# A change to a kernel

A Trainium2 kernel in Tile. Each change is traced through the code before it is run; then its result is given, and at the end why.

## The inputs

From the reference program:

~~~python
kernel_name = 'mk_seq_postln_d1_jaxref_r8_a663a2'
~~~

The reference program's inputs, by name, type and shape:

~~~text
L0_attn_x: float32 [1, 2048, 256]
L0_attn_Wq: float32 [256, 256]
L0_attn_Wkv_down: float32 [256, 64]
L0_attn_Wk_up: float32 [64, 256]
L0_attn_Wv_up: float32 [64, 256]
L0_ffn_gate_w: float32 [16, 256]
L0_ffn_w1: float32 [16, 176, 256]
L0_ffn_w2: float32 [16, 256, 176]
L0_ffn_w3: float32 [16, 176, 256]
L0_ffn_sw1: float32 [352, 256]
L0_ffn_sw2: float32 [256, 352]
L0_ffn_sw3: float32 [352, 256]
~~~

## The kernel

This version passes the check below. Parts that the changes do not touch are left out, as marked.

~~~python
from contextlib import ExitStack
import numpy as np
import concourse.bass as bass
import concourse.tile as tile
from concourse import mybir
from concourse._compat import with_exitstack
from concourse.masks import make_identity
F32 = mybir.dt.float32
I32 = mybir.dt.int32
AF = mybir.ActivationFunctionType
ALU = mybir.AluOpType
AX = mybir.AxisListType
PSUM = bass.MemoryType.PSUM
P = 128
S, E = 2048, 256
H, HD, LAT = 16, 16, 64
NOPE, RD = 4, 12
G = 4
PAD = 32
LOW = HD + NOPE
ONE = HD
CH = 512
NCH = S // CH
NEXP, INTER, SHARED = 16, 176, 352
NF = NEXP * INTER
FTOT = NF + SHARED
HK = INTER // 2
# ... lines 28 to 36 stand in the diff
NEG = -1.0e30
@with_exitstack
def block_kernel(
    ctx: ExitStack,
    tc: tile.TileContext,
    x: bass.AP,
    wq: bass.AP,
    wkd: bass.AP,
    wk: bass.AP,
    wv: bass.AP,
    rope: bass.AP,
    gate: bass.AP,
    w1: bass.AP,
    w3: bass.AP,
    w2: bass.AP,
    out: bass.AP,
):
    nc = tc.nc
    const = ctx.enter_context(tc.tile_pool(name="const", bufs=1))
    ident = const.tile([P, P], F32, tag="ident", name="ident")
    make_identity(nc, ident)
    qmask = const.tile([P, CH], F32, tag="qmask", name="qmask")
    nc.gpsimd.memset(qmask, 0.0)
    nc.gpsimd.affine_select(
        out=qmask, in_=qmask, pattern=[[-1, CH]], base=CH - P, channel_multiplier=1,
        compare_op=ALU.is_ge, fill=NEG,
    )
    eps = const.tile([P, 1], F32, tag="eps", name="eps")
    nc.gpsimd.memset(eps, EPS)
    gw = const.tile([P, 2, NEXP], F32, tag="gw", name="gw")
    rank = const.tile([P, NEXP], F32, tag="rank", name="rank")
    nc.gpsimd.iota(
        rank, pattern=[[-1, NEXP]], base=NEXP, channel_multiplier=0,
# ... lines 70 to 83 stand in the diff
    nc.gpsimd.affine_select(
        out=before, in_=before, pattern=[[1, P]], base=0, channel_multiplier=-1,
        compare_op=ALU.is_gt, fill=0.0,
    )
    ones = const.tile([P, P], F32, tag="ones", name="ones")
# ... lines 89 to 95 stand in the diff
        room, pattern=[[S, NEXP]], base=0, channel_multiplier=0,
        allow_small_or_imprecise_dtypes=True,
    )
# ... lines 99 to 104 stand in the diff
        pe(nc.tensor.matmul, *args, **kw)
    def transpose(*args):
        pe(nc.tensor.transpose, *args)
    def inverse_root(var, n, name):
        def tile_(tag, dtype=F32):
            return rt.tile([P, n], dtype, tag=f"{tag}{n}", name=f"{tag}_{name}")
        v, guess, y = tile_("nv"), tile_("ng", I32), tile_("ny", I32)
        nc.vector.tensor_scalar(v, var, EPS, None, ALU.add)
        nc.vector.tensor_scalar(guess, v.bitcast(I32), 1, None, ALU.logical_shift_right)
        nc.vector.tensor_scalar(y, guess, -1.0, float(0x5F3759DF), ALU.mult, ALU.add)
        y = y.bitcast(F32)
        for i in range(3):
            a, b = tile_(f"na{i}"), tile_(f"nb{i}")
            nc.vector.scalar_tensor_tensor(a, y, -0.5, y, ALU.mult, ALU.mult)
            nc.vector.tensor_tensor(a, a, v, ALU.mult)
            nc.vector.scalar_tensor_tensor(b, a, 1.5, y, ALU.add, ALU.mult)
            y = b
        return y
    x1T = xT
    def normed(c):
# ... lines 125 to 131 stand in the diff
        for k in range(2):
            pt = bank(f"pt1_{c}_{k}")
            for t in range(4):
                transpose(pt[:, t * P : (t + 1) * P], xr[c][:, t, k * P : (k + 1) * P], ident)
            nc.vector.tensor_copy(x1T[c][:, k, :], pt)
    def choose(c, bank):
        lg = bank(f"lg{c}")[:, : 4 * NEXP].rearrange("p (t n) -> p t n", n=NEXP)
        for t in range(4):
            for k in range(2):
                matmul(
                    lg[:, t, :], lhsT=x1T[c][:, k, t * P : (t + 1) * P], rhs=gw[:, k, :],
                    start=(k == 0), stop=(k == 1),
                )
        def small(tag, last=NEXP):
            return rt.tile([P, 4, last], F32, tag=tag, name=f"{tag}_{c}")
        def wide(a):
            return a.to_broadcast([P, 4, NEXP])
        ranks = rank.unsqueeze(1).to_broadcast([P, 4, NEXP])
        top = small("top", 1)
        nc.vector.tensor_reduce(top[:, :, 0], lg, AX.X, ALU.max)
        pr = small("pr")
        nc.vector.tensor_tensor(pr, lg, wide(top), ALU.subtract)
        nc.scalar.activation(pr, pr, AF.Exp)
        tot = small("tot", 1)
        nc.vector.tensor_reduce(tot[:, :, 0], pr, AX.X, ALU.add)
        nc.vector.reciprocal(tot, tot)
        nc.vector.tensor_tensor(pr, pr, wide(tot), ALU.mult)
        tiles = slice(4 * c, 4 * c + 4)
        def first_of_largest(of, j):
            best = gates[:, j, tiles].unsqueeze(2)
            nc.vector.tensor_reduce(best[:, :, 0], of, AX.X, ALU.max)
            hit = small(f"hit{j}")
            nc.vector.tensor_tensor(hit, of, wide(best), ALU.is_equal)
            nc.vector.tensor_tensor(hit, hit, ranks, ALU.mult)
# ... lines 166 to 172 stand in the diff
        both = small("both")
        nc.vector.tensor_tensor(both, hot[:, 0, tiles, :], hot[:, 1, tiles, :], ALU.add)
        return both
    def settle(c, bank, both):
        tiles = slice(4 * c, 4 * c + 4)
        pc = bank(f"pc1_{c}")[:, : 8 * NEXP].rearrange("p (a t n) -> p a t n", t=4, n=NEXP)
        every = both.rearrange("p t n -> p (t n)")
        for a, w in enumerate((before, ones)):
            matmul(
                pc[:, a].rearrange("p t n -> p (t n)"), lhsT=w, rhs=every, start=True, stop=True
            )
        base = rt.tile([P, 4, NEXP], F32, tag="base", name=f"base{c}")
        nc.vector.tensor_copy(base[:, 0, :], fill)
        for t in range(3):
            nc.vector.tensor_tensor(base[:, t + 1, :], base[:, t, :], pc[:, 1, t, :], ALU.add)
        nc.vector.tensor_tensor(fill, base[:, 3, :], pc[:, 1, 3, :], ALU.add)
        nc.vector.tensor_tensor(base, base, pc[:, 0], ALU.add)
        of = rt.tile([P, 2, 4, NEXP], F32, tag="of", name=f"of{c}")
# ... lines 191 to 199 stand in the diff
            put = nc.gpsimd.indirect_dma_start(
                out=xg[:, :],
# ... lines 202 to 211 stand in the diff
        wk1 = att.enter_context(tc.tile_pool(name="wk1", bufs=1))
        wk2 = att.enter_context(tc.tile_pool(name="wk2", bufs=2))
        wk3 = att.enter_context(tc.tile_pool(name="wk3", bufs=3))
        wkp = att.enter_context(tc.tile_pool(name="wkp", bufs=9))
# ... lines 216 to 234 stand in the diff
            for j in range(4):
                r = PAD * j
                if queries:
                    queue.dma_start(out=cq[c][r : r + LOW], in_=of[:LOW, 0, :])
                    queue.dma_start(out=cq[c][r + LOW : r + PAD], in_=of[NOPE:HD, 1, :])
# ... lines 240 to 285 stand in the diff
                nc.sync.dma_start(
                    out=w13[:, k, :, j * INTER : (j + 1) * INTER],
                    in_=w[k * P : (k + 1) * P, :NF].rearrange("p (n f) -> p n f", f=INTER),
                )
            nc.sync.dma_start(
                out=(sw1, sw3)[j], in_=w[:, NF:].rearrange("(k p) f -> p k f", p=P)
# ... lines 292 to 332 stand in the diff
            pq = bank(f"pq{g}_{c}")
            for k in range(2):
                matmul(
                    pq, lhsT=wqs[:, k, g * P : (g + 1) * P], rhs=xT[c][:, k, :],
                    start=(k == 0), stop=(k == 1),
                )
# ... lines 339 to 361 stand in the diff
                self.n = CH if kc < c else (t + 1) * P
                if (g, c) not in pm:
                    pm[g, c] = wk3.tile([P, 4, 4, NCH], F32, tag="pm", name=f"pm{g}_{c}")
            def products(self, heads):
                g, c, t, kc, n = self.g, self.c, self.t, self.kc, self.n
                self.ps = {}
                for j in heads:
                    r = PAD * j
                    self.ps[j] = bank(f"m{g}_{c}_{t}_{kc}_{j}")
                    matmul(
                        self.ps[j][:, :n], lhsT=qs[g, c][r : r + PAD, t * P : (t + 1) * P],
                        rhs=ks[g, kc][r : r + PAD, :n], start=True, stop=True,
                    )
            def reductions(self):
                t, kc, n = self.t, self.kc, self.n
                for j, ps in self.ps.items():
                    to = pm[self.g, self.c][:, t, j, kc : kc + 1]
# ... lines 379 to 400 left out
        class Weighted:
# ... lines 402 to 416 left out
            def exponentials(self):
                g, c, kb, n0 = self.g, self.c, self.kb, self.n0
                for j, ps in self.ps.items():
                    pr = wkp.tile([P, CH], F32, tag="pr", name=f"p{g}_{c}_{kb}_{j}")
# ... lines 421 to 428 left out
            def values(self, half):
# ... lines 430 to 442 left out
                if self.last and half != 0:
                    av = wk1.tile([P, CH], F32, tag="avs", name=f"avs{g}_{c}")
                    nc.scalar.copy(av, avs[g, c])
                    avs[g, c] = av
        def finish(g, c):
            po = ps_sc.tile([P, 4, 4, PAD], F32, tag="sc", name=f"po{g}_{c}")
            for t in range(4):
                transpose(
                    po[:, t].rearrange("p h d -> p (h d)"), avs[g, c][:, t * P : (t + 1) * P], ident
                )
            rs = wk2.tile([P, 4, 4, 1], F32, tag="rs", name=f"rs{g}_{c}")
            nc.vector.reciprocal(rs, po[:, :, :, ONE : ONE + 1])
            oh = wk2.tile([P, 4, 4, HD], F32, tag="oh", name=f"oh{g}_{c}")
            nc.vector.tensor_tensor(oh, po[:, :, :, :HD], rs.to_broadcast([P, 4, 4, HD]), ALU.mult)
            xg = xr[c][:, :, g * 4 * HD : (g + 1) * 4 * HD]
            adder = nc.vector if g == G - 1 else nc.gpsimd
            adder.tensor_tensor(xg, xg, oh.rearrange("p t h d -> p t (h d)"), ALU.add)
# ... lines 460 to 466 stand in the diff
            return [(g, c, t, c) for t in reversed(range(4))]
        def whole_m(g, c):
            return [(g, c, t, kc) for t in range(4) for kc in range(c)]
        def diagonal_s(g, c):
            return [(g, c, 4 * c + t) for t in range(4)]
        def whole_s(g, c, kcs):
            return [(g, c, 4 * kc + t) for kc in kcs for t in range(4)]
        def add(ms, ss, pattern=None):
            ms, ss = list(ms), list(ss)
            pattern = pattern or "1" * max(len(ms), len(ss))
            for p in pattern:
                steps.append((ms.pop(0) if ms else None, ss.pop(0) if p == "1" else None))
            assert not ms and not ss, (ms, ss)
        add(diagonal_m(0, 0), [], "0000")
        add(whole_m(0, 1), [], "0000")
        add(diagonal_m(0, 1), diagonal_s(0, 0))
        add(whole_m(0, 2), whole_s(0, 1, [0]), "00011011")
        add(diagonal_m(0, 2), diagonal_s(0, 1))
        add(whole_m(0, 3), whole_s(0, 2, [0, 1]), "000111101111")
        add(diagonal_m(0, 3), diagonal_s(0, 2))
        m = whole_m(1, 3)
        add(m[:4], [], "0000")
        add(diagonal_m(1, 3), diagonal_s(0, 3))
        add(m[4:] + diagonal_m(1, 2), whole_s(0, 3, [0, 1, 2]))
        for g in range(1, G):
            m = whole_m(g, 1)
# ... lines 493 to 510 stand in the diff
                m_first.setdefault(m[:2], i)
                m_last[m[:2]] = i
            if s:
                s_first.setdefault(s[:2], i)
                s_last[s[:2]] = i
        at = {}
        chosen = {}
        def put(step, what, *args):
            at.setdefault(step, []).append(lambda: what(*args))
# ... lines 520 to 523 left out
        ):
            if what is prologue:
                put(step, what, c)
            else:
                put(step, what, 0, c)
        for g in range(1, G):
            for c in range(NCH):
                put(m_first[g, 3] - 15 + 3 * c, project_k, g, c)
                put(m_first[g, c] - 4, project_q, g, c)
                put(s_first[g, 3] + (5, 1, -3, -5)[c], project_v, g, c)
        for (g, c), i in m_last.items():
            def late(i=i, g=g, c=c):
                nm = negated(g, c)
                put(i + 2, shift, g, c, nm)
# ... lines 538 to 555 stand in the diff
        prologue(1)
        prior = None
        step = 0
        while step < len(steps) or prior or at:
# ... lines 560 to 562 left out
            if m and s:
                for half in range(2):
                    s.products((2, 3) if half == 0 else (0, 1))
                    m.products((0, 1) if half == 0 else (2, 3))
# ... lines 567 to 583 left out
    fp1 = ctx.enter_context(tc.tile_pool(name="fp1", bufs=1))
    fp2 = ctx.enter_context(tc.tile_pool(name="fp2", bufs=2))
    fp3 = ctx.enter_context(tc.tile_pool(name="fp3", bufs=3))
    fp4 = ctx.enter_context(tc.tile_pool(name="fp4", bufs=4))
    fp8 = ctx.enter_context(tc.tile_pool(name="fp8", bufs=8))
    ps_a = ctx.enter_context(tc.tile_pool(name="ps_a", bufs=2, space=PSUM))
    w2r = fp1.tile([HK, 2, NEXP, E], F32, tag="w2r", name="w2r")
# ... lines 591 to 593 left out
            in_=w2[:NF, :].rearrange("(n j q) e -> j q n e", j=2, q=HK)[j],
        )
    blocks = fp1.tile([P, 1], F32, tag="blocks", name="blocks")
    nc.gpsimd.iota(
# ... lines 598 to 603 stand in the diff
        out=upto, in_=upto, pattern=[[1, NEXP], [-1, NEXP]], base=0, channel_multiplier=0,
        compare_op=ALU.is_ge, fill=0.0,
    )
    z = fp1.tile([P, TT, E], F32, tag="z", name="z")
    def spare(name):
        return ps_a.tile([P, CH], F32, tag="t", name=name)
    hs = {}
    def shared_hidden(c, i):
        o, m = SCH[i]
        pss = []
        for w in (sw1, sw3):
            ph = ps_a.tile([P, CH], F32, tag="h", name=f"h{c}_{i}")
            for k in range(2):
                matmul(
                    ph[:m, :], lhsT=w[:, k, o : o + m], rhs=x1T[c][:, k, :],
                    start=(k == 0), stop=(k == 1),
                )
            pss.append(ph)
        u = fp2.tile([P, CH], F32, tag="u", name=f"u{c}_{i}")
        nc.scalar.activation(u[:m, :], pss[0][:m, :], AF.Silu)
        hs[c, i] = fp4.tile([P, CH], F32, tag="h", name=f"sh{c}_{i}")
        nc.vector.tensor_tensor(hs[c, i][:m, :], u[:m, :], pss[1][:m, :], ALU.mult)
    def shared_out(c):
        for half in range(2):
            pz = ps_a.tile([P, 2, E], F32, tag="y", name=f"pz{c}_{half}")
            for t in range(2):
                o = (2 * half + t) * P
                for i, (_, m) in enumerate(SCH):
                    matmul(
                        pz[:, t, :], lhsT=hs[c, i][:m, o : o + P], rhs=sw2[:m, i, :],
                        start=(i == 0), stop=(i == NSC - 1),
# ... lines 635 to 641 stand in the diff
            shared_hidden(c, i)
        shared_out(c)
    def table():
        count = fp1.tile([P, NEXP], F32, tag="count", name="count")
        nc.vector.tensor_tensor(count, fill, room, ALU.subtract)
        whole = fp1.tile([P, NEXP], I32, tag="whole", name="whole")
        nc.vector.tensor_scalar(whole, count, float(P - 1), None, ALU.add)
        nc.vector.tensor_scalar(whole, whole, 7, None, ALU.logical_shift_right)
        nb = fp1.tile([P, NEXP], F32, tag="nb", name="nb")
        nc.vector.tensor_copy(nb, whole)
        ends = fp1.tile([P, NEXP, NEXP], F32, tag="ends", name="ends")
        nc.vector.tensor_tensor(
            ends, upto, nb.unsqueeze(1).to_broadcast([P, NEXP, NEXP]), ALU.mult
        )
        end = fp1.tile([P, NEXP], F32, tag="end", name="end")
        nc.vector.tensor_reduce(end, ends, AX.X, ALU.add)
        past = fp1.tile([P, NEXP], F32, tag="past", name="past")
        nc.vector.tensor_scalar(past, end, blocks, None, ALU.is_le)
        owner = fp1.tile([P, 1], F32, tag="owner", name="owner")
        nc.vector.tensor_reduce(owner, past, AX.X, ALU.add)
        nc.vector.tensor_scalar(owner, owner, float(NEXP - 1), None, ALU.min)
        nc.vector.tensor_tensor(past, past, nb, ALU.mult)
        first = fp1.tile([P, 1], F32, tag="first", name="first")
        nc.vector.tensor_reduce(first, past, AX.X, ALU.add)
        nc.vector.tensor_tensor(first, blocks, first, ALU.subtract)
        nc.vector.tensor_scalar(
            first, first, float(S // P - 1), float(P), ALU.min, ALU.mult
        )
        row = fp1.tile([P, 1], I32, tag="row", name="row")
# ... lines 671 to 693 stand in the diff
            row[b : b + 1, 0:1], engines=[mybir.EngineType.SP],
# ... lines 695 to 712 stand in the diff
            transpose(px[:, k, :], xb[b][:, k * P : (k + 1) * P], ident)
        xbT[b] = fp3.tile([P, 2, P], F32, tag="xbT", name=f"xbT{b}")
        nc.vector.tensor_copy(xbT[b], px)
    def hidden(b, own):
        expert[b] = nc.values_load(
            own[b : b + 1, 0:1], engines=[mybir.EngineType.PE], min_val=0, max_val=NEXP - 1,
            skip_runtime_bounds_check_because="a count of experts, held below their number",
        )
        ph = ps_a.tile([P, 2 * INTER], F32, tag="h", name=f"ph{b}")
        for k in range(2):
            matmul(
                ph, lhsT=xbT[b][:, k, :],
                rhs=w13[:, k].rearrange("p n f -> p (n f)")[
                    :, bass.ds(expert[b] * (2 * INTER), 2 * INTER)
# ... lines 727 to 729 left out
        u = fp2.tile([P, INTER], F32, tag="ru", name=f"ru{b}")
        nc.scalar.activation(u, ph[:, :INTER], AF.Silu)
        us[b] = fp2.tile([P, INTER], F32, tag="rh", name=f"rh{b}")
        nc.vector.tensor_tensor(us[b], u, ph[:, INTER:], ALU.mult)
    def turn_hidden(b):
        pT = ps_a.tile([P, 2, P], F32, tag="t", name=f"pT{b}")
        for k in range(2):
# ... lines 737 to 743 stand in the diff
                py, lhsT=hT[b][:, k, :],
                rhs=w2r[:, k].rearrange("p n e -> p (n e)")[:, bass.ds(expert[b] * E, E)],
                start=(k == 0), stop=(k == 1),
# ... lines 747 to 809 stand in the diff
    )
    emb = np.arange(S, dtype=np.float32)[None, :] * freqs[:, None].astype(np.float32)
    half = RD // 2
    t = np.zeros((PAD, 2, S), np.float32)
    t[:NOPE, 0] = 1.0
    t[ONE, 0] = 1.0
    t[NOPE : NOPE + half, 0] = t[NOPE + half : HD, 0] = np.cos(emb)
    t[NOPE : NOPE + half, 1] = -np.sin(emb)
    t[NOPE + half : HD, 1] = np.sin(emb)
    return t
def _rotation_operands(w, ones_row):
    even = list(range(NOPE, HD, 2))
    odd = list(range(NOPE + 1, HD, 2))
# ... lines 823 to 830 left out
def kernel(**inputs):
# ... lines 832 to 834 left out
    wv = np.zeros((LAT + 1, H, PAD), np.float32)
# ... lines 836 to 851 left out
    args = [
        nc.dram_tensor(k, v.shape, mybir.dt.from_np(v.dtype), kind="ExternalInput").ap()
        for k, v in arrays.items()
    ]
    args.append(nc.dram_tensor("out_0_dram", (S, E), F32, kind="ExternalOutput").ap())
# ... lines 857 to 860 left out
~~~

## The check

Each version is built for the chip and then run in the instruction-level simulator with its race detector on. The run must end, and the outputs must be finite and agree with the reference within bounds. A version can fail by a data race, a semaphore race, a deadlock, NaN or inf, wrong values, a read of memory that it has not written, or a refusal by the build. The simulator fills memory that was never written with NaN and refuses most reads of bytes that still belong to an earlier tile. Tile gives a tile its slot at its first write; tiles of one tag take their slots in the order in which the code first writes them, while other ready work may be reordered; a deadlock over slots is found when the kernel is built.

## Change 1, to the kernel above

~~~diff
--- before.py
+++ after.py
@@ -28,9 +28,9 @@
 SCH = [(0, P), (P, P), (2 * P, SHARED - 2 * P)]
 NSC = len(SCH)
 TT = S // P
+ROW = E + 2
 NBLK = (2 * S - NEXP) // P + NEXP
-WARM = 3
-LAST = 1
+LAST = 2
 DEPTH = 6
 SCALE = 0.25
 EPS = 1e-5
@@ -70,14 +70,14 @@
         allow_small_or_imprecise_dtypes=True,
     )
     mv = const.tile([P, S // P, 2], F32, tag="mv", name="mv")
-    xr = [const.tile([P, 4, E], F32, tag=f"xr{c}", name=f"xr{c}") for c in range(NCH)]
+    xr = [const.tile([P, 4, ROW], F32, tag=f"xr{c}", name=f"xr{c}") for c in range(NCH)]
     w13 = const.tile([P, 2, NEXP, 2 * INTER], F32, tag="w13", name="w13")
     sw1 = const.tile([P, 2, SHARED], F32, tag="sw1", name="sw1")
     sw3 = const.tile([P, 2, SHARED], F32, tag="sw3", name="sw3")
     sw2 = const.tile([P, NSC, E], F32, tag="sw2", name="sw2")
     dram = ctx.enter_context(tc.tile_pool(name="dram", bufs=1, space=bass.MemoryType.DRAM))
-    xg = dram.tile([NEXP * S, E], F32, tag="xg", name="xg")
-    yg = dram.tile([NBLK * P, E], F32, tag="yg", name="yg")
+    xg = dram.tile([NEXP * S, ROW], F32, tag="xg", name="xg")
+    yg = dram.tile([2 * S + 2 * P, E], F32, tag="yg", name="yg")
     xT = [const.tile([P, 2, CH], F32, tag=f"xT{c}", name=f"xT{c}") for c in range(NCH)]
     before = const.tile([P, P], F32, tag="before", name="before")
     nc.gpsimd.memset(before, 1.0)
@@ -89,7 +89,6 @@
     nc.gpsimd.memset(ones, 1.0)
     hot = const.tile([P, 2, TT, NEXP], F32, tag="hot", name="hot")
     gates = const.tile([P, 2, TT], F32, tag="gates", name="gates")
-    place = const.tile([P, 2, TT], F32, tag="place", name="place")
     slot = const.tile([P, 2, TT], I32, tag="slot", name="slot")
     room = const.tile([P, NEXP], F32, tag="room", name="room")
     nc.gpsimd.iota(
@@ -99,6 +98,18 @@
     fill = const.tile([P, NEXP], F32, tag="fill", name="fill")
     nc.gpsimd.tensor_copy(fill, room)
     rt = ctx.enter_context(tc.tile_pool(name="rt", bufs=2))
+    number = const.tile([P, TT + 1], F32, tag="number", name="number")
+    nc.gpsimd.iota(
+        number, pattern=[[2 * P, TT + 1]], base=0, channel_multiplier=2,
+        allow_small_or_imprecise_dtypes=True,
+    )
+    for c in range(NCH):
+        nc.gpsimd.tensor_copy(
+            xr[c][:, :, E : E + 1], number[:, 4 * c : 4 * c + 4].unsqueeze(2)
+        )
+    blank = hot.rearrange("p j t n -> p (j t n)")[:, :ROW]
+    nc.gpsimd.memset(blank, 0.0)
+    nc.gpsimd.tensor_copy(blank[:, E : E + 1], number[:, TT:])
     def pe(op, *args, **kw):
         tc.keep_in_program_order(op(*args, **kw))
     def matmul(*args, **kw):
@@ -125,7 +136,7 @@
         rstd = inverse_root(mv[:, 4 * c : 4 * c + 4, 1], 4, f"ln{c}")
         for t in range(4):
             nc.vector.tensor_scalar(
-                xr[c][:, t, :], xr[c][:, t, :], mv[:, 4 * c + t, 0:1], rstd[:, t : t + 1],
+                xr[c][:, t, :E], xr[c][:, t, :E], mv[:, 4 * c + t, 0:1], rstd[:, t : t + 1],
                 ALU.subtract, ALU.mult,
             )
     def turned(c, bank):
@@ -166,7 +177,9 @@
             at = small(f"at{j}", 1)
             nc.vector.tensor_reduce(at[:, :, 0], hit, AX.X, ALU.max)
             nc.vector.tensor_tensor(hot[:, j, tiles, :], ranks, wide(at), ALU.is_equal)
-        first_of_largest(pr, 0)
+            return at
+        at = first_of_largest(pr, 0)
+        nc.gpsimd.tensor_copy(xr[c][:, :, E + 1 : ROW], at)
         rest = small("rest")
         nc.vector.scalar_tensor_tensor(rest, hot[:, 0, tiles, :], -2.0, pr, ALU.mult, ALU.add)
         first_of_largest(rest, 1)
@@ -191,9 +204,22 @@
         nc.vector.tensor_tensor(
             of, hot[:, :, tiles, :], base.unsqueeze(1).to_broadcast([P, 2, 4, NEXP]), ALU.mult
         )
-        nc.vector.tensor_reduce(place[:, :, tiles], of, AX.X, ALU.add)
-        nc.vector.tensor_copy(slot[:, :, tiles], place[:, :, tiles])
+        place = rt.tile([P, 2, 4], F32, tag="place", name=f"place{c}")
+        nc.vector.tensor_reduce(place, of, AX.X, ALU.add)
+        nc.vector.tensor_copy(slot[:, :, tiles], place)
     scattered = []
+    def disjoint(those, group, put):
+        if those:
+            tc.declare_no_dep(put, group=group, reason="no two go to the same rows")
+        tc.add_to_no_dep_group(group, put)
+        those.append(put)
+    def wait_for(those, load):
+        for put in those:
+            tc.add_manual_dep(
+                load.ins, put.name,
+                mybir.DependencyInfo(mybir.DependencyClass.Sync, mybir.DependencyReason.DATA),
+                reason="rows of any scatter",
+            )
     def scatter(c, t):
         i = 4 * c + t
         for j in range(2):
@@ -202,10 +228,7 @@
                 out_offset=bass.IndirectOffsetOnAxis(ap=slot[:, j, i : i + 1], axis=0),
                 in_=xr[c][:, t, :], in_offset=None,
             ).ins
-            if scattered:
-                tc.declare_no_dep(put, group="scatter", reason="no two go to the same rows")
-            tc.add_to_no_dep_group("scatter", put)
-            scattered.append(put)
+            disjoint(scattered, "scatter", put)
     with ExitStack() as att:
         ap1 = att.enter_context(tc.tile_pool(name="ap1", bufs=1))
         kv = att.enter_context(tc.tile_pool(name="kv", bufs=8))
@@ -216,19 +239,15 @@
         ps_sc = att.enter_context(tc.tile_pool(name="ps_sc", bufs=7, space=PSUM))
         ps_av = att.enter_context(tc.tile_pool(name="ps_av", bufs=1, space=PSUM))
         wqs = ap1.tile([P, 2, G * P], F32, tag="wqs", name="wqs")
-        wkds = ap1.tile([P, 2, 2 * LAT], F32, tag="wkds", name="wkds")
-        wks = ap1.tile([P, G * P], F32, tag="wks", name="wks")
-        wvs = ap1.tile([P, G * P], F32, tag="wvs", name="wvs")
-        unit = ap1.tile([P, 1], F32, tag="unit", name="unit")
-        nc.vector.tensor_reduce(
-            unit, ident.rearrange("p (h d) -> p h d", d=PAD)[:, :, ONE], AX.X, ALU.add
-        )
+        wkds = ap1.tile([P, 2, LAT], F32, tag="wkds", name="wkds")
+        wks = ap1.tile([LAT + 1, 2, G * P], F32, tag="wks", name="wks")
+        wvs = ap1.tile([LAT + 1, G * P], F32, tag="wvs", name="wvs")
         cs = [ap1.tile([P, 2, CH], F32, tag=f"cs{c}", name=f"cs{c}") for c in range(NCH)]
         cq = [ap1.tile([P, CH], F32, tag=f"cq{c}", name=f"cq{c}") for c in range(NCH)]
-        ckv = [ap1.tile([2 * LAT, CH], F32, tag=f"ckv{c}", name=f"ckv{c}") for c in range(NCH)]
+        ckv = [ap1.tile([LAT + 1, CH], F32, tag=f"ckv{c}", name=f"ckv{c}") for c in range(NCH)]
         def load_x(c):
             nc.sync.dma_start(
-                out=xr[c], in_=x[c * CH : (c + 1) * CH, :].rearrange("(t p) e -> p t e", p=P)
+                out=xr[c][:, :, :E], in_=x[c * CH : (c + 1) * CH, :].rearrange("(t p) e -> p t e", p=P)
             )
         def load_rope(c, queries, queue):
             of = rope[:, :, c * CH : (c + 1) * CH]
@@ -240,46 +259,24 @@
                 else:
                     queue.dma_start(out=cs[c][r : r + LOW], in_=of[:LOW])
                     queue.dma_start(out=cs[c][r + LOW : r + PAD], in_=of[NOPE:HD])
+        load_x(0)
+        nc.sync.dma_start(out=wkds, in_=wkd.rearrange("(k p) l -> p k l", p=P))
+        nc.sync.dma_start(out=wks, in_=wk)
+        load_rope(0, False, nc.sync)
+        nc.scalar.dma_start(out=wqs, in_=wq[:, 0, :].rearrange("(k p) m -> p k m", p=P))
         sines = [wkp.tile([P, G * P], F32, tag="pr", name=f"sines{k}") for k in range(2)]
-        def load_weights(groups, queue):
-            of = slice(groups.start * P, groups.stop * P)
-            for a in range(2):
-                queue.dma_start(out=wks[a * LAT : (a + 1) * LAT, of], in_=wk[:LAT, a, of])
-            queue.dma_start(
-                out=wqs[:, :, of], in_=wq[:, 0, of].rearrange("(k p) m -> p k m", p=P)
-            )
-            for k in range(2):
-                queue.dma_start(out=sines[k][:, of], in_=wq[k * P : (k + 1) * P, 1, of])
-        def doubled(groups):
-            def by_head(a):
-                return a[:, groups.start * P : groups.stop * P].rearrange("p (h d) -> p h d", d=PAD)
-            w = by_head(wks)
-            nc.gpsimd.tensor_copy(w[:, :, LOW:], w[:, :, NOPE:HD])
-            for k in range(2):
-                w, o = by_head(wqs[:, k]), by_head(sines[k])
-                nc.gpsimd.tensor_copy(w[:, :, LOW:], o[:, :, NOPE:HD])
-        load_x(0)
-        for a in range(2):
-            nc.scalar.dma_start(
-                out=wkds[:, :, a * LAT : (a + 1) * LAT], in_=wkd.rearrange("(k p) l -> p k l", p=P)
-            )
-        load_weights(range(0, 1), nc.scalar)
-        load_rope(0, False, nc.sync)
+        for k in range(2):
+            nc.scalar.dma_start(out=sines[k], in_=wq[k * P : (k + 1) * P, 1, :])
+        load_rope(0, True, nc.scalar)
         load_x(1)
-        load_rope(0, True, nc.scalar)
-        doubled(range(0, 1))
-        for a in range(2):
-            nc.sync.dma_start(out=wvs[a * LAT : (a + 1) * LAT], in_=wv[:LAT])
+        nc.sync.dma_start(out=wvs, in_=wv)
+        load_x(2)
         load_rope(1, False, nc.sync)
         load_rope(1, True, nc.sync)
-        load_x(2)
-        load_weights(range(1, G), nc.sync)
-        doubled(range(1, G))
-        load_rope(2, False, nc.sync)
-        load_rope(2, True, nc.sync)
         load_x(3)
-        load_rope(3, False, nc.sync)
-        load_rope(3, True, nc.sync)
+        for c in (2, 3):
+            load_rope(c, False, nc.sync)
+            load_rope(c, True, nc.sync)
         nc.sync.dma_start(out=gw, in_=gate.rearrange("(k p) n -> p k n", p=P))
         for j, w in ((0, w1), (1, w3)):
             for k in range(2):
@@ -292,41 +289,42 @@
             )
         for i, (o, m) in enumerate(SCH):
             nc.sync.dma_start(out=sw2[:m, i, :], in_=w2[NF + o : NF + o + m, :])
-        zero = hot[:, 0]
-        nc.gpsimd.memset(zero, 0.0)
         for e in range(NEXP):
             nc.sync.dma_start(
-                out=xg[e * S : (e + 1) * S, :].rearrange("(p r) e -> p r e", p=P),
-                in_=zero.rearrange("p t n -> p (t n)").unsqueeze(1).to_broadcast([P, TT, E]),
-            )
+                out=xg[e * S : (e + 1) * S, :].rearrange("(r p) e -> p r e", p=P),
+                in_=blank.unsqueeze(1).to_broadcast([P, TT, ROW]),
+            )
+        for a in range(2):
+            w = wks[:, a].rearrange("p (h d) -> p h d", d=PAD)
+            nc.gpsimd.tensor_copy(w[:, :, LOW:], w[:, :, NOPE:HD])
+        for k in range(2):
+            w, o = (a.rearrange("p (h d) -> p h d", d=PAD) for a in (wqs[:, k], sines[k]))
+            nc.gpsimd.tensor_copy(w[:, :, LOW:], o[:, :, NOPE:HD])
         qs, ks, vs, qa, pm, avs = {}, {}, {}, {}, {}, {}
         def bank(name):
             return ps_sc.tile([P, CH], F32, tag="sc", name=name)
         def prologue(c):
-            copy = nc.scalar.copy if c else nc.vector.tensor_copy
             for k in range(2):
                 pt = bank(f"pt{c}_{k}")
                 for t in range(4):
                     transpose(pt[:, t * P : (t + 1) * P], xr[c][:, t, k * P : (k + 1) * P], ident)
-                copy(xT[c][:, k, :], pt)
+                nc.scalar.copy(xT[c][:, k, :], pt)
+            nc.gpsimd.memset(ckv[c][LAT : LAT + 1, :], 1.0)
             pc = bank(f"pc{c}")
             for k in range(2):
                 matmul(
-                    pc, lhsT=wkds[:, k, :], rhs=xT[c][:, k, :], start=(k == 0), stop=(k == 1)
-                )
-            copy(ckv[c], pc)
+                    pc[:LAT, :], lhsT=wkds[:, k, :], rhs=xT[c][:, k, :],
+                    start=(k == 0), stop=(k == 1),
+                )
+            nc.scalar.copy(ckv[c][:LAT, :], pc[:LAT, :])
         def project_k(g, c):
             tmp = wk1.tile([P, 2, CH], F32, tag="rot", name=f"rot{g}_{c}")
-            pk = [bank(f"pk{g}_{c}_{a}") for a in range(2)]
             for a in range(2):
-                r = slice(a * LAT, (a + 1) * LAT)
+                pk = bank(f"pk{g}_{c}_{a}")
                 matmul(
-                    pk[a], lhsT=wks[r, g * P : (g + 1) * P], rhs=ckv[c][r], start=True, stop=True
-                )
-            nc.vector.scalar_tensor_tensor(
-                tmp[:, 0, :], pk[0], unit, cs[c][:, 0, :], ALU.add, ALU.mult
-            )
-            nc.vector.tensor_tensor(tmp[:, 1, :], pk[1], cs[c][:, 1, :], ALU.mult)
+                    pk, lhsT=wks[:, a, g * P : (g + 1) * P], rhs=ckv[c], start=True, stop=True
+                )
+                nc.vector.tensor_tensor(tmp[:, a, :], pk, cs[c][:, a, :], ALU.mult)
             ks[g, c] = kv.tile([P, CH], F32, tag="k", name=f"k{g}_{c}")
             nc.gpsimd.tensor_tensor(ks[g, c], tmp[:, 0, :], tmp[:, 1, :], ALU.add)
         def project_q(g, c):
@@ -339,23 +337,14 @@
             qs[g, c] = wk3.tile([P, CH], F32, tag="q", name=f"q{g}_{c}")
             nc.vector.tensor_tensor(qs[g, c], pq, cq[c], ALU.mult)
         def project_v(g, c):
-            pv = [bank(f"pv{g}_{c}_{a}") for a in range(2)]
+            pv = bank(f"pv{g}_{c}")
             for b in range(4):
-                a = b % 2
-                r = slice(a * LAT, (a + 1) * LAT)
                 matmul(
-                    pv[a][:, (b // 2) * P : (b // 2 + 1) * P],
-                    lhsT=ckv[c][r, b * P : (b + 1) * P],
-                    rhs=wvs[r, g * P : (g + 1) * P], start=True, stop=True,
-                )
-            v = kv.tile([P, CH], F32, tag="v", bufs=6, name=f"v{g}_{c}")
-            for a in range(2):
-                nc.scalar.copy(
-                    v.rearrange("p (b a m) -> p b a m", a=2, m=P)[:, :, a, :],
-                    pv[a][:, : 2 * P].rearrange("p (b m) -> p b m", m=P),
-                )
-            nc.gpsimd.memset(v.rearrange("p (h d) -> p h d", d=PAD)[:, :, ONE : ONE + 1], 1.0)
-            vs[g, c] = v
+                    pv[:, b * P : (b + 1) * P], lhsT=ckv[c][:, b * P : (b + 1) * P],
+                    rhs=wvs[:, g * P : (g + 1) * P], start=True, stop=True,
+                )
+            vs[g, c] = kv.tile([P, CH], F32, tag="v", bufs=6, name=f"v{g}_{c}")
+            nc.scalar.copy(vs[g, c], pv)
         class Maxima:
             def __init__(self, g, c, t, kc):
                 self.g, self.c, self.t, self.kc = g, c, t, kc
@@ -460,7 +449,7 @@
             if g == G - 1:
                 for t in range(4):
                     st = wk2.tile([P, 6], F32, tag="st", name=f"st{c}_{t}")
-                    nc.vector.bn_stats(st, xr[c][:, t, :])
+                    nc.vector.bn_stats(st, xr[c][:, t, :E])
                     nc.vector.bn_aggr(mv[:, 4 * c + t, :], st)
         steps = []
         def diagonal_m(g, c):
@@ -493,18 +482,17 @@
             add(whole_m(g, 2), whole_s(g, 3, [2, 1]))
             add(diagonal_m(g, 1), diagonal_s(g, 3))
             add(m, whole_s(g, 3, [0]))
-            add(diagonal_m(g, 0), diagonal_s(g, 2))
-            if g + 1 < G:
+            if g + 1 == G:
+                add(diagonal_m(g, 2), diagonal_s(g, 0))
+                add([], diagonal_s(g, 1) + whole_s(g, 1, [0]))
+                add([], whole_s(g, 2, [1, 0]) + diagonal_s(g, 2))
+            else:
+                add(diagonal_m(g, 0), diagonal_s(g, 2))
                 m = whole_m(g + 1, 3)
                 add(m[:8], whole_s(g, 2, [1, 0]))
                 add(diagonal_m(g + 1, 3), diagonal_s(g, 1))
                 add(m[8:], whole_s(g, 1, [0]))
-                add(diagonal_m(g + 1, 2), diagonal_s(g, 0))
-            else:
-                add([], whole_s(g, 2, [1, 0]))
-                add([], diagonal_s(g, 0))
-                add([], diagonal_s(g, LAST))
-                add([], whole_s(g, LAST, [0]))
+                add(diagonal_m(g + 1, 0 if g + 2 == G else 2), diagonal_s(g, 0))
         m_first, m_last, s_first, s_last = {}, {}, {}, {}
         for i, (m, s) in enumerate(steps):
             if m:
@@ -538,18 +526,15 @@
             put(i, late)
             assert i + 3 <= s_first[g, c]
         for (g, c), i in s_last.items():
-            put(i + 3, finish, g, c)
+            put(i + (3 if g + 1 < G else 2), finish, g, c)
             if g == G - 1:
-                put(i + 3, normed, c)
+                put(i + 2, normed, c)
                 if c != LAST:
                     put(i + 6, turned, c, bank)
-                    put(i + 8, lambda c=c: chosen.update({c: choose(c, bank)}))
-                    put(i + 12, lambda c=c: settle(c, bank, chosen[c]))
+                    put(i + 7, lambda c=c: chosen.update({c: choose(c, bank)}))
+                    put(i + 11, lambda c=c: settle(c, bank, chosen[c]))
                     for t in range(4):
-                        put(i + 13 + t, scatter, c, t)
-        warm = bank("warm")
-        for i in range(WARM):
-            matmul(warm, lhsT=ones, rhs=qmask, start=True, stop=True)
+                        put(i + 12, scatter, c, t)
         prologue(0)
         project_k(0, 0)
         project_q(0, 0)
@@ -598,6 +583,11 @@
         blocks, pattern=[[0, 1]], base=0, channel_multiplier=1,
         allow_small_or_imprecise_dtypes=True,
     )
+    order = fp1.tile([P, NBLK], F32, tag="order", name="order")
+    nc.gpsimd.iota(
+        order, pattern=[[1, NBLK]], base=0, channel_multiplier=0,
+        allow_small_or_imprecise_dtypes=True,
+    )
     upto = fp1.tile([P, NEXP, NEXP], F32, tag="upto", name="upto")
     nc.gpsimd.memset(upto, 1.0)
     nc.gpsimd.affine_select(
@@ -635,7 +625,7 @@
                     )
             nc.vector.tensor_tensor(
                 z[:, 4 * c + 2 * half : 4 * c + 2 * half + 2, :], pz,
-                xr[c][:, 2 * half : 2 * half + 2, :], ALU.add,
+                xr[c][:, 2 * half : 2 * half + 2, :E], ALU.add,
             )
     def shared(c):
         for i in range(NSC):
@@ -671,23 +661,18 @@
         nc.vector.scalar_tensor_tensor(row, owner, float(S), first, ALU.mult, ALU.add)
         own = fp1.tile([P, 1], I32, tag="own", name="own")
         nc.vector.tensor_copy(own, owner)
-        lead = fp1.tile([P, NEXP], F32, tag="lead", name="lead")
-        nc.vector.tensor_tensor(lead, end, nb, ALU.subtract)
-        nc.vector.scalar_tensor_tensor(lead, lead, float(P), room, ALU.mult, ALU.subtract)
-        return own, row, lead
-    def fetched(lead):
-        of = fp1.tile([P, 2 * TT, NEXP], F32, tag="of2", name="of2")
+        return own, row, end
+    def keys(end):
+        past = fp1.tile([P, NBLK, NEXP], F32, tag="pasts", name="pasts")
         nc.vector.tensor_tensor(
-            of, hot.rearrange("p j t n -> p (j t) n"),
-            lead.unsqueeze(1).to_broadcast([P, 2 * TT, NEXP]), ALU.mult,
-        )
-        off = fp1.tile([P, 2 * TT], F32, tag="off", name="off")
-        nc.vector.tensor_reduce(off, of, AX.X, ALU.add)
-        got = fp1.tile([P, 2, TT], I32, tag="got", name="got")
-        nc.vector.tensor_tensor(
-            got.rearrange("p j t -> p (j t)"), off, place.rearrange("p j t -> p (j t)"), ALU.add
-        )
-        return got
+            past, end.unsqueeze(1).to_broadcast([P, NBLK, NEXP]),
+            order.unsqueeze(2).to_broadcast([P, NBLK, NEXP]), ALU.is_le,
+        )
+        key = fp1.tile([P, NBLK], F32, tag="key", name="key")
+        nc.vector.tensor_reduce(key, past, AX.X, ALU.add)
+        nc.vector.tensor_scalar(key, key, float(NEXP - 1), None, ALU.min)
+        nc.vector.tensor_scalar(key, key, -1.0, float(NEXP), ALU.mult, ALU.add)
+        return key
     xb, xbT, us, hT, expert = {}, {}, {}, {}, {}
     def load_block(b, row):
         r = nc.values_load(
@@ -695,18 +680,11 @@
             min_val=0, max_val=NEXP * S - P,
             skip_runtime_bounds_check_because="an expert below their number, a block of its room",
         )
-        xb[b] = fp8.tile([P, E], F32, tag="xb", name=f"xb{b}")
+        xb[b] = fp8.tile([P, ROW], F32, tag="xb", name=f"xb{b}")
         load = nc.sync.dma_start(out=xb[b], in_=xg[bass.ds(r, P), :])
         tc.keep_in_program_order(load)
         if b == 0:
-            for put in scattered:
-                tc.add_manual_dep(
-                    load.ins, put.name,
-                    mybir.DependencyInfo(
-                        mybir.DependencyClass.Sync, mybir.DependencyReason.DATA
-                    ),
-                    reason="rows of any scatter",
-                )
+            wait_for(scattered, load)
     def turn(b):
         px = ps_a.tile([P, 2, P], F32, tag="t", name=f"px{b}")
         for k in range(2):
@@ -737,7 +715,8 @@
             transpose(pT[:HK, k, :], us[b][:, k * HK : (k + 1) * HK], ident)
         hT[b] = fp3.tile([HK, 2, P], F32, tag="hT", name=f"hT{b}")
         nc.scalar.copy(hT[b], pT[:HK])
-    def output(b):
+    back = []
+    def output(b, key):
         py = ps_a.tile([P, E], F32, tag="y", name=f"py{b}")
         for k in range(2):
             matmul(
@@ -747,63 +726,94 @@
             )
         yb = fp3.tile([P, E], F32, tag="yb", name=f"yb{b}")
         nc.scalar.copy(yb, py)
-        tc.keep_in_program_order(
-            nc.sync.dma_start(out=yg[b * P : (b + 1) * P, :], in_=yb)
-        )
-    def combine(i, got):
-        r = z[:, i, :]
-        for j in range(2):
-            g = fp8.tile([P, E], F32, tag="g", name=f"g{i}_{j}")
+        to = fp3.tile([P, 1], I32, tag="to", name=f"to{b}")
+        nc.vector.scalar_tensor_tensor(
+            to, xb[b][:, E + 1 : ROW], key[:, b : b + 1], xb[b][:, E : E + 1],
+            ALU.not_equal, ALU.add,
+        )
+        disjoint(
+            back, "back",
             nc.gpsimd.indirect_dma_start(
-                out=g, out_offset=None, in_=yg[:, :],
-                in_offset=bass.IndirectOffsetOnAxis(ap=got[:, j, i : i + 1], axis=0),
-            )
-            nc.vector.scalar_tensor_tensor(
-                r, g, gates[:, j, i : i + 1], r, ALU.mult, ALU.add
-            )
-        st = fp2.tile([P, 6], F32, tag="st2", name=f"st2_{i}")
-        nc.vector.bn_stats(st, r)
-        m2 = fp2.tile([P, 2], F32, tag="m2", name=f"m2_{i}")
-        nc.vector.bn_aggr(m2, st)
-        rs = fp2.tile([P, 1], F32, tag="rs2", name=f"rs2_{i}")
-        nc.scalar.activation(rs, m2[:, 1:2], AF.Sqrt, bias=eps)
-        nc.vector.reciprocal(rs, rs)
-        o = fp3.tile([P, E], F32, tag="o", name=f"o{i}")
-        nc.vector.tensor_scalar(o, r, m2[:, 0:1], rs, ALU.subtract, ALU.mult)
-        nc.sync.dma_start(out=out[i * P : (i + 1) * P, :], in_=o)
+                out=yg[:, :], out_offset=bass.IndirectOffsetOnAxis(ap=to[:, 0:1], axis=0),
+                in_=yb, in_offset=None,
+            ).ins,
+        )
+    def fetch(h):
+        got = fp4.tile([P, 2, 2, E], F32, tag="got", name=f"got{h}")
+        load = nc.sync.dma_start(
+            out=got,
+            in_=yg[h * 4 * P : (h + 1) * 4 * P, :].rearrange("(t p j) e -> p t j e", p=P, j=2),
+        )
+        tc.keep_in_program_order(load)
+        return got, load
+    def combine(h, got):
+        m2 = fp2.tile([P, 2, 2], F32, tag="m2", name=f"m2_{h}")
+        for t in range(2):
+            i = 2 * h + t
+            r = z[:, i, :]
+            for j in range(2):
+                nc.vector.scalar_tensor_tensor(
+                    r, got[:, t, j, :], gates[:, j, i : i + 1], r, ALU.mult, ALU.add
+                )
+            st = fp2.tile([P, 6], F32, tag="st2", name=f"st2_{i}")
+            nc.vector.bn_stats(st, r)
+            nc.vector.bn_aggr(m2[:, t, :], st)
+        rs = fp2.tile([P, 2, 2], F32, tag="rs2", name=f"rs2_{h}")
+        nc.scalar.activation(rs[:, 0, :], m2[:, :, 1], AF.Sqrt, bias=eps)
+        nc.vector.reciprocal(rs[:, 0, :], rs[:, 0, :])
+        nc.vector.scalar_tensor_tensor(
+            rs[:, 1, :], m2[:, :, 0], -1.0, rs[:, 0, :], ALU.mult, ALU.mult
+        )
+        o = fp3.tile([P, 2, E], F32, tag="o", name=f"o{h}")
+        for t in range(2):
+            nc.scalar.activation(
+                o[:, t, :], z[:, 2 * h + t, :], AF.Identity,
+                bias=rs[:, 1, t : t + 1], scale=rs[:, 0, t : t + 1],
+            )
+        nc.sync.dma_start(
+            out=out[h * 2 * P : (h + 1) * 2 * P, :].rearrange("(t p) e -> p t e", p=P), in_=o
+        )
     shared_hidden(3, 0)
     shared_hidden(3, 1)
     turned(LAST, spare)
     shared_hidden(3, 2)
     both = choose(LAST, spare)
     shared_out(3)
-    shared_hidden(2, 0)
+    shared_hidden(0, 0)
     settle(LAST, spare, both)
     for t in range(4):
         scatter(LAST, t)
-    own, row, lead = table()
-    shared_hidden(2, 1)
-    shared_hidden(2, 2)
-    shared_out(2)
-    shared(0)
+    own, row, end = table()
     for b in range(DEPTH + 2):
         load_block(b, row)
-    got = fetched(lead)
+    key = keys(end)
+    shared_hidden(0, 1)
+    shared_hidden(0, 2)
+    shared_out(0)
+    shared_hidden(1, 0)
     turn(0)
     turn(1)
     for b in range(NBLK):
         hidden(b, own)
         if b > 0:
-            output(b - 1)
+            output(b - 1, key)
         turn_hidden(b)
         if b + 2 < NBLK:
             turn(b + 2)
         if b + DEPTH + 2 < NBLK:
             load_block(b + DEPTH + 2, row)
-    output(NBLK - 1)
+    output(NBLK - 1, key)
+    shared_hidden(1, 1)
+    shared_hidden(1, 2)
+    shared_out(1)
     shared(LAST)
-    for i in reversed(range(TT)):
-        combine(i, got)
+    fetched = {}
+    for n, h in enumerate((6, 7, 0, 1, 2, 3, 4, 5)):
+        fetched[h], load = fetch(h)
+        if n == 0:
+            wait_for(back, load)
+    for h in fetched:
+        combine(h, fetched[h])
 def _rope_rows():
     freqs = np.float32(1.0) / np.float32(10000.0) ** (
         np.arange(0, RD, 2, dtype=np.float32) / np.float32(RD)
~~~

### Trace

1. Hunks in order.
- Constants: ROW = 258, LAST = 2, WARM removed.
- `xr` rows and `xg` rows widen to ROW; `yg` becomes 4352 rows.
- Const `place` removed.
- `number` iota; `xr[:, :, E]` filled; `blank` aliases 258 columns of `hot`.
- `normed`, `bn_stats`, `load_x`, `shared_out` restricted to `:E`.
- `choose` writes `at` into `xr[:, :, E+1]`.
- `place` moves to `rt`; `disjoint` and `wait_for` helpers.
- `wkds` shrinks to 64 columns, `wks`, `wvs`, `ckv` to 65 rows; `unit` removed.
- Load order, `sines` under tag "pr", `xg` fill from `blank`, weight doubling.
- `prologue`, `project_k`, `project_v` use a ones row.
- Step schedule of groups 2 and 3; `put` offsets; warm matmuls removed.
- `order`, `keys`, `xb` of ROW columns, scatter `output` into `yg` (group "back"), `fetch` (tag "got", fp4), new `combine`, tail order.

2. Is every chunk scheduled once? The line printed before the hunk is `m = whole_m(g, 1)`. For g < 3 the next group's `whole_m(g+1, 3)` and `diagonal_m(g+1, 3)` run, then the diagonal of chunk 2, or of chunk 0 when g+1 = 3. For g = 3: diagonal 0 came earlier, `whole_m(3, 2)` has 8 steps, `diagonal_m(3, 1)`, `m`, and `diagonal_m(3, 2)` follow. All maxima are covered. The s steps cover chunk 3 (8+4+4), chunk 0 (4), chunk 1 (4+4) and chunk 2 (8+4).

3. Does `assert i + 3 <= s_first[g, c]` hold for g = 3? Let T be the step where `whole_m(3, 2)` starts.
- m: diagonal (3,0) at T-4..T-1, whole (3,2) T..T+7, diagonal (3,1) T+8..11, whole (3,1) T+12..15, diagonal (3,2) T+16..19.
- s: (3,3) T..T+15, (3,0) T+16..19, (3,1) T+20..27, (3,2) T+28..39.
- m_last (3,3) = T-9 (diagonal T-12..T-9, `m[8:]` T-8..T-5 gives T-5): T-2 <= T. (3,0): T+2 <= T+16. (3,1): T+18 <= T+20. (3,2): T+22 <= T+28. All hold, and chunk 2 ends last, matching LAST = 2.

4. Do the tags "q" and "pm" (wk3, 3 slots) deadlock? `project_q(3, c)` goes at m_first - 4: chunk 3 at T-24, chunk 0 at T-8, chunk 2 at T-4, chunk 1 at T+4. Group 2's s steps end: (2,2) at T-13, (2,1) at T-5, (2,0) at T-1.
- If `qs` is freed by `shift` (m_last + 2): q(2,0) ends near T-19, q(3,3) at T-3, q(3,0) at T+1. At T-4 live are (3,3), (3,0), (3,2): three. At T+4: (3,2), (3,1). This fits.
- `pm`: (3,3) T-20..T-5, (3,0) T-4..T-1, (3,2) T..T+19, (3,1) T+8..15. At most two or three live.
- The readers of `qs` and the tag of `qa` in `shift` and `Weighted` are left out. A shifted query for (3,0) made at T+1 is held until T+19, beside (3,3) until T+15 and (3,1) from T+17, (3,2) from T+21: two live at most in group 3.

5. Key tiles, tag "k", 8 slots. `project_k(3, c)` at T-35+3c, all before first use at T-20 (`whole_m(3, 3)` reads chunks 0..2); chunk 3 at T-26 precedes T-12. These offsets hang on m_first[g, 3], which the hunk leaves in place. Value tiles: `project_v(3, 0)` at T+5, first needed at T+12 by `whole_s(3, 3, [0])`. Group 2's value tiles end by T, so six slots suffice as before.

6. Is `finish` at i+2 ordered after the copy of `avs`? `prior` in the loop suggests `values` trails by one step; those lines are left out. With a lag of one, the copy into tag "avs" comes at i+1, before i+2. `finish` is put before `normed` at the same step, so `mv` is written first.

7. Token rows. `number[p, i]` = 256 i + 2p = twice the token index; column TT gives 4096 + 2p. `blank` is memset over all 258 columns, then column E gets 4096 + 2p. The `xg` fill with "(r p)" gives row r·128 + p the value of partition p, so within any aligned block the unused rows carry distinct numbers. `blank` is a view of `hot`, so the later writes of `hot` in `choose` are write-after-read on one tile and wait for the 16 fill DMAs. These are all issued before the attention code and wait on nothing from it.

8. `xr[:, :, E+1]` is written by `nc.gpsimd.tensor_copy(xr[c][:, :, E + 1 : ROW], at)` in `choose`, before `scatter` reads the full row. `at` is an SBUF tile of `rt`, legal for GpSimd. For LAST, `choose` precedes `scatter(LAST, t)`. Every other reader takes `:E` or column slices below 256.

9. Target rows in `yg`. `at` is the rank 16 - n of the first expert n; `key[:, b]` = 16 - min(count of ends <= b, 15) = rank of the owner. `to` = (at != key) + 2·token: 2·token for the first choice, 2·token+1 for the second. Pad rows have at = 0, key >= 1, so 4097 + 2p, at most 4351 < 4352. Indices are unique inside one DMA.

10. Do two scatters of group "back" hit the same rows? `disjoint` declares "no two go to the same rows" and removes their ordering. Block 0 and block 1 differ on real tokens. But each expert's last block is partly filled: counts average 4096/16 = 256, and a count not divisible by 128 leaves pad rows at the high partitions. Partition 127 is padding in nearly every expert's last block, and each writes `yg` row 4097 + 254 = 4351.
- NBLK = 4080 // 128 + 16 = 47, with 47·128 - 4096 = 1920 surplus rows over only 128 dump rows, so overlap is certain by counting. Surplus blocks either read padding or, clamped by the `min`, repeat rows.
- What orders these writes? The tag "yb" has 3 slots, so the copy into `yb` of block b waits for scatter b-3 to complete, and scatter b follows that copy. Tag "to" likewise. Scatters three or more apart are ordered; neighbours at distance one or two are not.
- Neighbours that both pad: the trailing blocks. With about 40 blocks used, b = 40..46 belong to owner 15 with `first` beyond its count, all padding; blocks 45 and 46 both write rows 4097 + 2p for every p. Experts' last blocks two apart overlap too.
- The Trainium skill, DMA: Bandwidth & Descriptors, states that the same queue does not order two DMAs and only the completion semaphore does. These are two unordered writes to the same DRAM bytes, with different SBUF sources. The rows are never fetched (`fetch` reads up to row 4095), so values stay right.

11. Does `fetch` wait? `wait_for(back, load)` binds the first load to all 47 scatters; later loads follow on the same issuing queue through `keep_in_program_order`, and waits happen at the sequencer before dispatch. Every row 0..4095 is written, one per token and choice. "(t p j)" matches 2·(128t + p) + j.

12. Slots of "got": 8 fetches, 4 slots. Fetch 2 (fifth) needs `combine(6)` to finish reading; the readers are Vector instructions. The `out` stores on sync are not chained in program order, and "o" has 3 slots. The fifth to seventh fetch need combines 6, 7, 0, whose readers come early. The eighth needs the Vector reads of `combine(1)`, which do not need its `o` slot. The stores may be placed between loads, so no cycle forms.

13. Slots of "xb": 8 slots, now read until `output(b)` at trip b+1. `load_block(b + 8)` is written at the end of trip b, before `output(b)` in code. It waits for `to` of block b, a Vector instruction needing only `xb[b]`, `key` and a "to" slot. `turn(b+2)` needs only earlier loads, and the sync queue no longer carries the `yb` stores. The wait resolves. `hs[1, 0]` holds one of four fp4 "h" slots over the loop without rivals.

14. Attention operands. `wks` takes `wk` whole as [65, 2, 512], consistent with `wv` built with LAT + 1 rows; the host lines for `wk` are left out. The memset on partition 64 starts at a quadrant boundary. `pc[:LAT]` is written and read alike. Each `pv` quarter is a single start/stop matmul. Space: "got" costs 4·4 KiB, "pasts" 3 KiB, while "g" (8 KiB) and "of2" (2 KiB) go; the total cannot be formed.

15. Weighing. No build fault shows in the printed lines, and the real rows are complete and correct. The overlap of step 10 occurs on every run: adjacent padding blocks write the same dump rows of `yg` with the ordering explicitly declared away and only a distance-three chain left. The forecast is a write-after-write data race in DRAM. A pass would require the detector to overlook those indirect writes; a slot deadlock in the unseen attention lines is the lesser risk.

Verdict before the run: it fails with a data race (chance of passing: 36 in 100).

### Result

The version failed with a data race.

~~~text
RaceCondition: Single-core race (core 0)
WRITE(yg_85) without proper synchronization with prior op WRITE(yg_85) that updates DMASW5_49 to 80, but this WRITE only waited on DMASW5_49 >= 64. Both are SDMA packets (numbered per (queue, engine) ring, over the whole run, in the order their producers registered them): prior is packet #37 on SWDGE queue 0 (qPoolDynamic) engine 8; current is packet #39 on SWDGE queue 0 (qPoolDynamic) engine 8: same ring (engine 8), but no packet from #37 up to (not including) #39 carries DMB or WB, and a bit on the later packet itself orders nothing before it. Remedy: DMB or WB on the earlier packet (or one  [cut]
Prior Instruction I-7746 :  PL DMACopy wait:S[Activation_49]>=714 out=[dt.float32@yg_85_set:[[256, 4352], [1, 256]]] in=[dt.float32@yb5_7740_set:[[256, 128], [1, 256]], dt.int32@to5_7742_set:[[1, 128], [1, 1]], R[Pool_last_index_7744]] queue=qPoolDynamic mode=Copy oob_is_err=True cce_op=AluOpType.bypass single_packet=False ant_dge_precooked=False  update:S[DMASW5_49]+=16
Current Instruction I-7816 :  PL DMACopy wait:S[Activation_49]>=720 out=[dt.float32@yg_85_set:[[256, 4352], [1, 256]]] in=[dt.float32@yb7_7810_set:[[256, 128], [1, 256]], dt.int32@to7_7812_set:[[1, 128], [1, 1]], R[Pool_last_index_7814]] queue=qPoolDynamic mode=Copy oob_is_err=True cce_op=AluOpType.bypass single_packet=False ant_dge_precooked=False  update:S[DMASW7_49]+=16
~~~

## Trying a fix

Step 10 found it: `yb5` and `yb7`, packets #37 and #39 on engine 8, DMASW5_49 needing 80 but only 64 waited on. Surplus blocks also repeat expert 15's real rows from `first` = 0, so separate dump rows would not suffice; the scatters need ordering.

~~~diff
--- before.py
+++ after.py
@@ -732,6 +732,5 @@
             ALU.not_equal, ALU.add,
         )
-        disjoint(
-            back, "back",
+        back.append(
             nc.gpsimd.indirect_dma_start(
                 out=yg[:, :], out_offset=bass.IndirectOffsetOnAxis(ap=to[:, 0:1], axis=0),
~~~

Without the group, every scatter writes all of `yg` as far as Tile can tell, so each waits for its predecessor's completion, covering dump rows and repeated token rows alike. `back` still lists 47 scatters for the first fetch. No tile or byte is added; the new chain runs in program order, so a cycle is unlikely. The group "scatter" stays, its rows being distinct. What remains is a fault in later blocks or `combine` that the stop hid. Chance of passing: 85 in 100.

The patched version passed the check.

The pass confirms that a chain of scatters satisfies the check; the patched version was not run on a chip. It cures the fault but adds more order than needed: blocks of distinct target rows now wait for each other too, so the independence that the change declared for `back` is given up. Where blocks are surplus, the clamped `owner` and restarted `first` still make the first of them rewrite expert 15's rows, now in order. The try's "the scatters need ordering" therefore goes too far: dump rows for each block together with a mending of that in `table` would also make the targets distinct. Its "would not suffice" holds only if expert 15 has one or two blocks, a count that is not printed; from three blocks on, the slots of `yb` already order the repeats.

## Why change 1 failed

The Trainium skill, DMA: Bandwidth & Descriptors, gives the rule: one queue does not order a write after an earlier DMA's write; the later DMA has to wait for the earlier one's completion semaphore. Before the change, `yg[b * P : (b + 1) * P, :]` gave each block rows of its own. The 4096 real rows fill at least 32 blocks, so blocks 5 and 7 are not surplus, and the rows that they share can only be dump rows.

By the code only the checker objects: `fetch` reads rows 0 to 4095, and the repeated rows carry equal values.

The trace in hindsight. Step 10 decided it, with "last blocks two apart overlap too".

False or loose steps:
- Step 10, "`first` beyond its count, all padding": for surplus blocks `first` is b minus the blocks used, so it restarts at 0. With 40 used, block 40 rereads expert 15's first real block.
- Step 3, "m_last (3,3) = T-9": it is T-5, as the same step's bracket ends by saying.

Step 15 led with trailing blocks, but the reported race came earlier. Steps 4, 6 and 14 rested on left-out lines; the patched version passed with those lines unchanged. The detector does see indirect writes.

To carry over. When indirect scatters are declared independent of each other, compute the target index of every padding row and every surplus block, not only of the real tokens. A shared dump row or a repeated block makes the declaration false, and a race wherever no other wait orders the two writes; here the three slots of `yb` order only blocks three or more apart.
